# A change to a kernel

A Trainium2 kernel in raw Bass. Each change is traced through the code before it is run; then its result is given, and at the end why.

## The inputs

From the reference program:

~~~python
kernel_name = 'mk_adj_ffn_d1_adj_r2_495cfe'
_drawn_inputs = setup_inputs
def setup_inputs(seed: int=0):
    np.random.seed(seed)
    _w = jnp.asarray
    def _rec_inputs():
        import jax
        import jax.numpy as jnp
        _gk = jax.random.key(seed)
        x = 4.136e-05 + 0.9999 * jax.random.normal(jax.random.fold_in(_gk, 1), (2048, 256), jnp.float32)
        _a = jax.random.bernoulli(jax.random.fold_in(_gk, 2), 0.00195312, (2048, 2048))
        _a = jnp.logical_or(_a, jnp.swapaxes(_a, -1, -2))
        _af = _a.astype(jnp.float32)
        adj = _af
        return (x, adj)
    x, adj = _rec_inputs()
    def _L0_gnn_setup():
        import jax, jax.numpy as jnp
        import numpy as np
        N = 8192
        D_IN = 256
        D_OUT = 256
        AVG_DEG = 32.0
        key = jax.random.key(seed)
        k1, k2, k3, k4 = jax.random.split(key, 4)
        p = AVG_DEG / N
        adjacency = (jax.random.uniform(k1, (N, N)) < p).astype(jnp.float32)
        adjacency = jnp.maximum(adjacency, adjacency.T)
        node_degree = jnp.sum(adjacency, axis=1, keepdims=True) + 1.0
        x = jax.random.normal(k2, (N, D_IN), dtype=jnp.float32)
        W = jax.random.normal(k3, (D_IN, D_OUT), dtype=jnp.float32) * (1.0 / np.sqrt(D_IN))
        b = jax.random.normal(k4, (D_OUT,), dtype=jnp.float32) * 0.01
        return {'x': x, 'adjacency': adjacency, 'node_degree': node_degree, 'W': W, 'b': b}
    _L0_gnn_all = _L0_gnn_setup()
    _L0_gnn_in = {k: v for k, v in _L0_gnn_all.items() if k in ('W', 'b')}
    del _L0_gnn_all
    def _L0_ffn_setup():
        import jax, jax.numpy as jnp
        import numpy as np
        E = 8
        K = 1
        D = 256
        I = 1024
        B, T = (2, 1024)
        key = jax.random.key(seed)
        ks = jax.random.split(key, 7)
        s = 0.02
        x = jax.random.normal(ks[0], (B, T, D), jnp.float32)
        gate_w = jax.random.normal(ks[1], (E, D), jnp.float32) * s
        w1 = jax.random.normal(ks[2], (E, I, D), jnp.float32) * s
        w2 = jax.random.normal(ks[3], (E, D, I), jnp.float32) * s
        w3 = jax.random.normal(ks[4], (E, I, D), jnp.float32) * s
        sw1 = jax.random.normal(ks[5], (I, D), jnp.float32) * s
        sw2 = jax.random.normal(ks[6], (D, I), jnp.float32) * s
        return {'x': x, 'gate_w': gate_w, 'w1': w1, 'w2': w2, 'w3': w3, 'sw1': sw1, 'sw2': sw2}
    _L0_ffn_all = _L0_ffn_setup()
    _L0_ffn_in = {k: v for k, v in _L0_ffn_all.items() if k in ('gate_w', 'w1', 'w2', 'w3', 'sw1', 'sw2')}
    del _L0_ffn_all
    return {'x': x, 'adj': adj, 'L0_gnn_W': _L0_gnn_in['W'], 'L0_gnn_b': _L0_gnn_in['b'], 'L0_ffn_gate_w': _L0_ffn_in['gate_w'], 'L0_ffn_w1': _L0_ffn_in['w1'], 'L0_ffn_w2': _L0_ffn_in['w2'], 'L0_ffn_w3': _L0_ffn_in['w3'], 'L0_ffn_sw1': _L0_ffn_in['sw1'], 'L0_ffn_sw2': _L0_ffn_in['sw2']}
def setup_inputs(seed=0):
    import zlib
    import numpy as np
    out = dict(_drawn_inputs(seed))
    spreads = {}
    factors = {'L0_gnn_b': 8.0}
    for name, (base, spread) in spreads.items():
        noise = np.random.default_rng([zlib.crc32(name.encode()), seed]).standard_normal(out[name].shape)
        drawn = base * np.exp(spread * noise) if base else spread * noise
        out[name] = jnp.asarray(drawn.astype(out[name].dtype))
    for name, factor in factors.items():
        out[name] = (out[name] * factor).astype(out[name].dtype)
    return out
~~~

## The kernel

This version passes the check below. Parts that the changes do not touch are left out, as marked.

~~~python
from contextlib import ExitStack
import concourse.bass as bass
from concourse import mybir
F32 = mybir.dt.float32
F32R = mybir.dt.float32r
BF16 = mybir.dt.bfloat16
I32 = mybir.dt.int32
U32 = mybir.dt.uint32
ALU = mybir.AluOpType
ACT = mybir.ActivationFunctionType
AX_X = mybir.AxisListType.X
P = 128
BANK = 512
EPS = 1e-5
def gnn_moe(nc, x_in, adj_t, w_in, b_in, gate_t, experts, sw1_t, sw2_t, out):
    N, D = x_in.shape
    E = gate_t.shape[1]
    I = sw1_t.shape[1]
    NT = N // P
    KD = D // P
    NI = I // P
    QT = BANK // P
    NQ = NT // QT
    CJ = 2
    NC = NT // CJ
    RAW = 4
    TURN = NT - 4
    AR = 4
    HALF = 2 * P
    NB = 2 * NQ * NI
# ... lines 31 to 38 left out
    IH = I // BANK
    assert KD == 2 and IH == 2 and NT == NQ * QT and RAW % 2 == 0 and NC % RAW == 0
# ... lines 41 to 48 left out
    def place(name, shape, dtype, at=None):
# ... lines 50 to 53 left out
        where = top if at is None else at
# ... lines 55 to 62 left out
    xfT_hi = place("xfT_hi", [P, 2, KD, BANK], F32R)
    xfT_lo = place("xfT_lo", [P, 2, KD, BANK], F32R)
# ... lines 65 to 76 left out
    before = place("before", [P, P], BF16)
    gate_r = place("gate_r", [P, KD, 2 * E], F32R)
    gate_out = place("gate_out", [P, BANK], F32)
# ... lines 80 to 119 left out
    sw1_hi = place("sw1_hi", [P, KD, I], F32R)
    sw1_lo = place("sw1_lo", [P, KD, I], F32R)
    sw2_r = place("sw2_r", [P, NI, 2, D], F32R)
    sil = place("sil", [P, I], F32, sw_at)
    hid = place("hid", [P, I], F32, sw_at)
    hidT_hi = place("hidT_hi", [P, NI, P], F32R, sw_at)
    hidT_lo = place("hidT_lo", [P, NI, P], F32R, sw_at)
# ... lines 127 to 130 left out
    ering = place("ering", [P, 2, 2, WCOL], F32R)
    zz = place("zz", [P, NT, 2, D], F32R, front)
    araw = place("araw", [P, RAW, CJ, BANK], F32, front)
    a_hi = place("a_hi", [P, AR, BANK], F32R, front)
    a_lo = place("a_lo", [P, AR, BANK], F32R, front)
    sw1_raw = place("sw1_raw", [P, KD, I], F32, front)
    sw2_raw = place("sw2_raw", [P, NI, D], F32, front)
    w_raw = place("w_raw", [P, KD, D], F32, front)
    w_hi = place("w_hi", [P, KD, D], F32R, front)
    w_lo = place("w_lo", [P, KD, D], F32R, front)
    bias = place("bias", [P, D], F32, front)
    agg_at = [front[0]]
    xnT_hi = place("xnT_hi", [P, 2, KD, P], F32R, front)
    xnT_lo = place("xnT_lo", [P, 2, KD, P], F32R, front)
    agg = place("agg", [P, QT, D], F32, agg_at)
# ... lines 146 to 152 stand in the diff
    FIRST_ROWS = 3
    STORE_FROM = 3 * EC + ER
    with ExitStack() as ctx:
        bank = [ctx.enter_context(nc.psum_tensor(f"bank{i}", [P, BANK], F32)) for i in range(8)]
        def acc(q, it):
            return bank[(4 if q % 2 else 0) + it]
        def other(q):
            return 0 if q % 2 else 4
        def xf_bank(q, b):
            return bank[other(q + 1) + b]
        def gate_bank(q):
            return bank[4 if q == NQ - 1 else other(q + 1) + 2]
        def logit_in(q):
            return bank[(4, 0, 7, 5)[q]][:, 0:QT * 2 * E]
        def rank_in(q, first, n):
            at = QT * 2 * E + first
            return bank[(4, 0, 7, 5)[q]][:, at:at + n]
        def degree_in(q):
            return bank[other(q) + (3 if q > 0 else 1)][:, 0:QT]
        def up_bank(m):
            stage = min(m // (2 * NI), NQ - 2)
            return bank[(4 if m >= (2 * NQ - 1) * NI else other(stage + 1)) + m % 2]
        def shared_bank(hq, k):
            if hq % 2:
                return acc(min(hq // 2 + 1, NQ - 1), 2 + k)
            return bank[other(min(hq // 2, NQ - 2) + 1) + 2 + k]
        def sem(name):
            return ctx.enter_context(nc.semaphore(name))
        x_loaded = [sem(f"x_loaded{g}") for g in range(NQ)]
        bias_loaded = sem("bias_loaded")
        w_loaded = sem("w_loaded")
        shared_loaded = sem("shared_loaded")
        gate_loaded = sem("gate_loaded")
        adj_loaded = [sem(f"adj_loaded{r}") for r in range(RAW)]
        consts = sem("consts")
        pool_self = sem("pool_self")
# ... lines 189 to 194 stand in the diff
        ln_ready = sem("ln_ready")
        xnT_ps = sem("xnT_ps")
        xnT_hi_ok = sem("xnT_hi_ok")
        xnT_lo_ok = sem("xnT_lo_ok")
        z_ps = sem("z_ps")
        z_hi_ok = sem("z_hi_ok")
        z_ok = sem("z_ok")
        z_copied = sem("z_copied")
        bias_added = sem("bias_added")
        adj_hi_ok = sem("adj_hi_ok")
        adj_lo_ok = sem("adj_lo_ok")
        adj_counted = sem("adj_counted")
        agg_tile = sem("agg_tile")
        agg_sum = sem("agg_sum")
        deg_ps = sem("deg_ps")
        dinv_ok = sem("dinv_ok")
        agg_copied = sem("agg_copied")
        agg_free = sem("agg_free")
        xfT_ps = sem("xfT_ps")
        xfT_hi_ok = sem("xfT_hi_ok")
        xfT_lo_ok = sem("xfT_lo_ok")
# ... lines 216 to 224 left out
        sh_free = sem("sh_free")
# ... lines 226 to 245 left out
        hid_ok = sem("hid_ok")
        hidT_ps = sem("hidT_ps")
        hidT_hi_ok = sem("hidT_hi_ok")
        hidT_lo_ok = sem("hidT_lo_ok")
        steps_done = sem("steps_done")
        y_copied = sem("y_copied")
        y_ok = sem("y_ok")
        token_ok = sem("token_ok")
        x2_stored = sem("x2_stored")
        out_stored = sem("out_stored")
        def two_tiles(xfT, q, b):
            return xfT[:, q % 2, :, b * HALF:(b + 1) * HALF].rearrange("p k (t n) -> p t k n", t=2)
        def raw_at(e, c):
            slot = c % ER if isinstance(e, int) and e < 2 else c
            return slot, eraw[:, slot, :] if slot < ER else eraw_more[:, slot - ER, :]
        def raws_loaded(e, c):
# ... lines 262 to 267 stand in the diff
            if isinstance(s, int) and s == 1:
                return bank[5][:, HALF:HALF + D]
            return bank[7][:, 0:D]
        block = ctx.enter_context(nc.Block())
        @block.sync
        def _(sp):
            def rows_of_x(g):
                sp.dma_start(resid[:, g * QT:(g + 1) * QT, :],
                             x_in[g * QT * P:(g + 1) * QT * P, :].rearrange("(t p) d -> p t d", p=P)
                             ).then_inc(x_loaded[g], 16)
            def chunk(q, c, n):
                if n is not None:
                    sp.wait_ge(adj_lo_ok, (n - RAW + 1) * CJ)
                    sp.wait_ge(adj_counted, (n - RAW + 1) * CJ)
                src = adj_t[c * CJ * P:(c + 1) * CJ * P, bass.ds(q * BANK, BANK)]
                sp.dma_start(araw[:, c % RAW, :, :], src.rearrange("(j p) i -> p j i", p=P)
                             ).then_inc(adj_loaded[c % RAW], 16)
            rows_of_x(0)
            for c in range(NC):
                if c + 1 < NQ:
                    rows_of_x(c + 1)
                chunk(0, c, c if c >= RAW else None)
            with sp.Fori(1, NQ) as q:
                for c in range(NC):
                    chunk(q, c, q * NC + c)
            def rows_of_out(first, last):
                sp.dma_start(out[first * P:last * P, :].rearrange("(t p) d -> p t d", p=P), resid[:, first:last, :]
                             ).then_inc(x2_stored, 16)
            sp.wait_ge(sh_free, NT // 2)
            rows_of_out(0, NT // 2)
            for e in range(E):
                for c in range(EC):
# ... lines 300 to 321 left out
                    if n == STORE_FROM:
                        sp.wait_ge(sh_free, 2 * 2 * NQ)
# ... lines 324 to 328 left out
        def _(pool):
# ... lines 330 to 358 left out
            def adj_lows(q, first, last):
                for j in range(first, last):
                    adj_low(j % (RAW * CJ), q * NT + j)
            def adj_low(u, n):
                pool.wait_ge(adj_hi_ok, n + 1)
                pool.tensor_tensor(a_lo[:, u % AR, :], araw[:, u // CJ, u % CJ, :],
                                   a_hi[:, u % AR, :].bitcast(F32), ALU.subtract).then_inc(adj_lo_ok, 1)
            def first_lows():
                pool.wait_ge(bias_loaded, 16)
                for t in range(NT):
                    adj_low(t % (RAW * CJ), t)
                    pool.wait_ge(z_copied, t + 1)
                    pool.tensor_tensor(norm[:, t, :], norm[:, t, :], bias[:], ALU.add).then_inc(bias_added, 1)
            def shared_lows(first, n):
                if n == 0:
                    return
                def one(u, m):
                    pool.wait_ge(sh_hi, m + 1)
                    pool.tensor_tensor(gel_lo[:, u, :], gel[:, u, :], gel_hi[:, u, :].bitcast(F32),
                                       ALU.subtract).then_inc(sh_lo, 1)
                if n == 2:
                    for u in range(2):
                        one(u, first + u)
                else:
                    with pool.Fori(0, n // 2) as m:
                        for u in range(2):
                            one(u, m * 2 + (first + u))
# ... lines 386 to 391 left out
            def low(e, slot, c, first=False):
                if c * ECW in EP:
                    h = EP.index(c * ECW)
                    if first:
# ... lines 396 to 398 left out
                raw_slot, raw = raw_at(e, c)
                pool.wait_ge(eraw_loaded[raw_slot], raws_loaded(e, c))
                pool.tensor_tensor(ering[:, slot, 1, c * ECW:(c + 1) * ECW], raw,
                                   ering[:, slot, 0, c * ECW:(c + 1) * ECW].bitcast(F32),
                                   ALU.subtract).then_inc(elo_ok, 1)
            def expert(e, slot, last=None, ahead=None, next_at=EC - 3):
                for c in range(EC):
                    static = isinstance(e, int)
                    if c == EC // 4 and last is not None:
                        pool.wait_ge(steps_done, last)
# ... lines 409 to 422 left out
            def scatter(q, first, last):
                pool.wait_ge(pos_ok, q + 1)
                for t in range(q * QT + first, q * QT + last):
# ... lines 426 to 429 left out
            adj_lows(1, 0, AR)
            for q in range(1, NQ):
                adj_lows(q, AR, NT)
                if q >= 2:
                    scatter(q - 2, 0, QT)
                if q < NQ - 1:
                    shared_lows((q - 1) * 2 * NI, NI)
                    for j in range(AR):
                        adj_lows(q + 1, j, j + 1)
                        shared_lows((q - 1) * 2 * NI + NI + j * NI // AR, NI // AR)
            shared_lows(LAST, 2)
            pool.wait_ge(agg_sum, NQ)
            pool.wait_ge(adj_counted, NQ * NT)
            for h in range(3):
                expert_high(0, 0, h, ehi_first)
                shared_lows(LAST + 2 + 2 * h, 2)
            shared_lows(LAST + 8, 2)
            pool.wait_ge(ln_ready, 2 * NT)
            for h in range(3):
                expert_high(1, 1, h)
            for i in range(QT):
                scatter(2, i, i + 1)
                shared_lows(LAST + 10 + 2 * i, 2)
            for i in range(QT):
                scatter(3, i, i + 1)
                shared_lows(LAST + 18 + 2 * i, 2)
# ... lines 456 to 473 left out
        def _(act):
# ... lines 475 to 479 left out
            def stds(k):
                act.wait_ge(var_ready, QT * (k + 1))
                act.activation(std[:], mv[:, :, 1], ACT.Sqrt, bias=eps[:, 0:1]).then_inc(std_ready, 1)
            def xn_high(t):
# ... lines 484 to 486 left out
                act.activation(xnT_hi[:, t % 2], bank[4 + t % 2][:, 0:D].rearrange("p (k n) -> p k n", k=KD),
                               ACT.Copy).then_inc(xnT_hi_ok, 1)
            def z_high(t):
                act.wait_ge(z_ps, t + 1)
                act.activation(zz[:, t, 0, :], bank[6 + t % 2][:, 0:D], ACT.Copy).then_inc(z_hi_ok, 1)
                act.activation(norm[:, t, :], bank[6 + t % 2][:, 0:D], ACT.Copy).then_inc(z_copied, 1)
            def adj_high(u, loads, used):
# ... lines 494 to 496 left out
                act.activation(a_hi[:, u % AR, :], araw[:, u // CJ, u % CJ, :], ACT.Copy).then_inc(adj_hi_ok, 1)
            act.wait_ge(dve_consts, 1)
            load_table(ACT.Sqrt)
            stds(0)
            act.wait_ge(consts, 1)
            act.activation(ident_r[:], ident[:], ACT.Copy).then_inc(split_hi, 1)
            act.wait_ge(w_loaded, 16)
            act.activation(w_hi[:], w_raw[:], ACT.Copy).then_inc(split_hi, 1)
            xn_high(0)
            LATER = (6, 9)
            for t in range(NT):
                if t % QT == 2 and t // QT + 1 < NQ:
                    stds(t // QT + 1)
                if t + 1 < NT:
                    xn_high(t + 1)
                adj_high(t % (RAW * CJ), t // (RAW * CJ) + 1, t - AR + 1 if t >= AR else None)
                z_high(t)
                if t == LATER[0]:
                    act.dma_start(gate_raw[:], gate_t.rearrange("(k p) n -> p k n", p=P)).then_inc(gate_loaded, 16)
                    act.dma_start(sw1_raw[:], sw1_t.rearrange("(k p) n -> p k n", p=P)).then_inc(shared_loaded, 16)
                elif t == LATER[1]:
                    act.dma_start(sw2_raw[:], sw2_t.rearrange("(k p) n -> p k n", p=P)).then_inc(shared_loaded, 16)
            def adj_highs(q, first, last):
                for j in range(first, last):
                    n = q * NT + j
                    adj_high(n % (RAW * CJ), n // (RAW * CJ) + 1, n - AR + 1)
            def copy_sums(q):
                act.wait_ge(agg_sum, q + 1)
                for it in range(QT):
                    act.activation(agg[:, it, :], acc(q, it)[:, 0:D], ACT.Copy).then_inc(agg_copied, 1)
# ... lines 527 to 529 left out
            def xfT_highs(q):
                for b in range(2):
                    act.wait_ge(xfT_ps, 2 * q + b + 1)
                    act.activation(two_tiles(xfT_hi, q, b),
                                   xf_bank(q, b)[:, :].rearrange("p (t k n) -> p t k n", t=2, k=KD),
                                   ACT.Copy).then_inc(xfT_hi_ok, 1)
            def shared_blocks(first, n):
                def one(u, m, early):
                    act.wait_ge(sh_ps, m + 1)
                    if not early:
                        act.wait_ge(sh_lo, m - 1)
                    act.activation(gel[:, u, :], up_bank(first + u)[:, 0:HALF], ACT.Gelu).then_inc(sh_gelu, 1)
                    act.wait_ge(sh_gelu, m + 1)
                    if not early:
                        act.wait_ge(sh_used, m - 1)
                    act.activation(gel_hi[:, u, :], gel[:, u, :], ACT.Copy).then_inc(sh_hi, 1)
                skip = 2 if first == 0 else 0
                for m in range(skip):
                    one(m, m, True)
                if n - skip == 2:
                    for u in range(2):
                        one(u, first + skip + u, False)
                else:
# ... lines 553 to 572 stand in the diff
                copy_sums(q)
                load_table(ACT.Gelu)
                if q == 1:
# ... lines 576 to 584 stand in the diff
            shared_blocks(LAST, STD_AT)
            stds(2 * NQ - 1)
            tanh_of_z(NQ - 2)
            shared_blocks(LAST + STD_AT, XF_AT - STD_AT)
            xfT_highs(NQ - 1)
            shared_blocks(LAST + XF_AT, LATE_TANH_AT - XF_AT)
            tanh_of_z(NQ - 1)
            shared_blocks(LAST + LATE_TANH_AT, 3 * NI - LATE_TANH_AT)
            shared_blocks(LAST + 3 * NI, NI - 2)
            def load_rows(s, u):
                row = act.value_load(step_row[0:1, bass.ds(s, 1)], min_val=0, max_val=SPARE)
                act.dma_start(xs[:, u, :], sorted_x[bass.ds(row, P), :]).then_inc(xs_loaded[u], 16)
            def rows_high(n):
                act.wait_ge(xsT_ps, n)
                act.activation(xsT_hi[:], xsT_in(n - 1).rearrange("p (k n) -> p k n", k=KD), ACT.Copy
                               ).then_inc(xsT_hi_ok, 1)
            def silus(s):
                for h in range(IH):
                    act.wait_ge(up_ps, s * IH + (h + 1))
                    act.activation(sil[:, h * BANK:(h + 1) * BANK], bank[h][:, :], ACT.Silu).then_inc(silu_ok, 1)
            def y_copy(s):
                act.wait_ge(steps_done, s + 2)
                act.activation(y_rows[:, bass.ds(s, 1), :].rearrange("p a d -> p (a d)"), bank[6][:, 0:D],
                               ACT.Copy).then_inc(y_copied, 1)
            def hid_highs(s):
                for h in range(IH):
                    act.wait_ge(hidT_ps, s * IH + (h + 1))
                    act.activation(hidT_hi[:, h * 4:(h + 1) * 4, :],
                                   bank[4 + h][:, :].rearrange("p (k n) -> p k n", n=P), ACT.Copy
# ... lines 614 to 625 left out
            shared_blocks(NB - 2, 2)
# ... lines 627 to 637 left out
        def _(dve):
# ... lines 639 to 644 left out
            dve.memset(eps[:], EPS).then_inc(dve_consts, 1)
            def statistics(tiles_of, first, last):
                for i in range(first, last):
# ... lines 648 to 652 left out
            def variances(tiles_of):
                statistics(tiles_of, 0, QT)
                aggregates()
            def normalize(k, tiles_of, first=0, last=QT):
                if first == 0:
                    dve.wait_ge(std_ready, k + 1)
                    chained(dve.reciprocal(rstd[:], std[:]))
                    settle()
                for i, t in list(enumerate(tiles_of))[first:last]:
                    dve.tensor_scalar(norm[:, t, :], resid[:, t, :], mv[:, i, 0:1], rstd[:, i:i + 1],
                                      ALU.subtract, ALU.mult).then_inc(ln_ready, 1)
            def group(q):
                return range(q * QT, (q + 1) * QT)
            def xn_low(t):
                dve.wait_ge(xnT_hi_ok, t + 1)
                dve.tensor_tensor(xnT_lo[:, t % 2], bank[4 + t % 2][:, 0:D].rearrange("p (k n) -> p k n", k=KD),
                                  xnT_hi[:, t % 2].bitcast(F32), ALU.subtract).then_inc(xnT_lo_ok, 1)
            def z_low(t):
                dve.wait_ge(z_hi_ok, t + 1)
                dve.wait_ge(z_copied, t + 1)
                dve.tensor_tensor(zz[:, t, 1, :], bank[6 + t % 2][:, 0:D], zz[:, t, 0, :].bitcast(F32),
                                  ALU.subtract).then_inc(z_ok, 1)
            def count_chunk(q, r, loads, n, first):
                dve.wait_ge(adj_loaded[r], loads * 16)
                into = count[:, q % 2, :, :]
                if first:
# ... lines 679 to 684 left out
            variances(group(0))
            normalize(0, group(0))
            dve.wait_ge(w_loaded, 16)
            dve.wait_ge(split_hi, 2)
            dve.tensor_tensor(w_lo[:], w_raw[:], w_hi[:].bitcast(F32), ALU.subtract).then_inc(split_lo, 1)
            xn_low(0)
            for t in range(NT):
                if t + 1 < NT:
                    xn_low(t + 1)
                g, i = t // QT + 1, t % QT
                if g < NQ and i == 0:
                    dve.wait_ge(x_loaded[g], 16)
                    dve.wait_ge(ln_ready, g * QT)
                if g < NQ and i < 2:
                    statistics(group(g), 2 * i, 2 * i + 2)
                elif g < NQ:
                    normalize(g, group(g), 2 * (i - 2), 2 * (i - 1))
                z_low(t)
                if g < NQ and i == 1:
                    aggregates()
# ... lines 705 to 719 stand in the diff
                    count_chunk(q, c % RAW, n // RAW + 1, n, c == 0)
            def inverse_degree(q):
                dve.wait_ge(deg_ps, q + 1)
                chained(dve.tensor_scalar(deg[:], degree_in(q), 1.0, None, ALU.max))
                settle()
                dve.reciprocal(dinv2[:], deg[:]).then_inc(dinv_ok, 1)
            def first_products(q):
                dve.wait_ge(dinv_ok, q + 1)
                dve.wait_ge(bias_added, (q + 1) * QT)
                for it, t in enumerate(group(q)):
                    dve.wait_ge(agg_copied, q * QT + it + 1)
                    low = acc(q, it)[:, D:2 * D]
                    chained(dve.scalar_tensor_tensor(low, low, dinv2[:, it:it + 1], norm[:, t, :], ALU.mult, ALU.add))
            def finish_gnn(q):
                settle()
# ... lines 735 to 739 left out
                for it, t in enumerate(group(q)):
                    dve.scalar_tensor_tensor(resid[:, t, :], acc(q, it)[:, D:2 * D], 0.0, resid[:, t, :],
                                             ALU.max, ALU.add).then_inc(agg_free, 1)
                dve.wait_ge(agg_free, (q + 1) * QT)
            def xfT_lows(q):
                for b in range(2):
                    dve.wait_ge(xfT_hi_ok, 2 * q + b + 1)
                    dve.tensor_tensor(two_tiles(xfT_lo, q, b),
                                      xf_bank(q, b)[:, :].rearrange("p (t k n) -> p t k n", t=2, k=KD),
                                      two_tiles(xfT_hi, q, b).bitcast(F32),
                                      ALU.subtract).then_inc(xfT_lo_ok, 1)
            def copy_gate(q):
                dve.wait_ge(gate_ps, q + 1)
                dve.tensor_copy(gate_out[0:2 * E, :], gate_bank(q)[0:2 * E, :]).then_inc(gate_copied, 1)
            def logits(q):
                def part(w):
                    return logit_in(q).rearrange("p (t n) -> p t n", t=QT)[:, :, w * E:(w + 1) * E]
                at = logit[:, q * QT:(q + 1) * QT, :]
                dve.wait_ge(logit_ps, q + 1)
                chained(dve.tensor_copy(at, part(1)))
                settle()
                dve.tensor_tensor(at, part(0), at, ALU.add).then_inc(logit_ok, 1)
            def add_shared(hq):
                dve.wait_ge(sh_used, (hq + 1) * NI)
# ... lines 764 to 767 left out
                for k in range(2):
                    dve.tensor_tensor(resid[:, hq * 2 + k, :], shared_bank(hq, k)[:, D:2 * D],
                                      resid[:, hq * 2 + k, :], ALU.add).then_inc(sh_free, 1)
# ... lines 771 to 777 left out
            def choose(q):
                at = logit[:, q * QT:(q + 1) * QT, :]
                less = e_less[:, 0:QT, :]
                dve.wait_ge(logit_ok, q + 1)
                step(dve.tensor_reduce(top1[:], at, AX_X, ALU.max))
                step(dve.tensor_tensor(hot[:], at, over_e(top1[:]), ALU.is_equal))
# ... lines 784 to 787 left out
                dve.tensor_tensor(weight[:, 0, :], top1[:], top1[:], ALU.subtract).then_inc(z_top_ok, 1)
            def read_ranks(q):
                dve.wait_ge(rank_ps, q + 1)
                step(dve.tensor_tensor(r_a[:], rank_in(q, 0, QT * E).rearrange("p (t e) -> p t e", e=E),
                                       per_e(rank_base[:], QT), ALU.add))
                dve.tensor_tensor(rank_base[:], rank_in(q, QT * E, E), rank_base[:], ALU.add).then_inc(rank_read, 1)
            def place_rows(q):
                dve.wait_ge(rank_read, q + 1)
                step(dve.tensor_tensor(r_a[:], r_a[:], hot[:], ALU.mult))
                chained(dve.tensor_reduce(pos_f[:], r_a[:], AX_X, ALU.add))
                dve.wait_ge(tanh_ok, q + 1)
                step(dve.tensor_scalar(weight[:, 2, :], weight[:, 1, :], -1.0, 1.0, ALU.mult, ALU.add))
                step(dve.reciprocal(weight[:, 2, :], weight[:, 2, :]))
                step(dve.scalar_tensor_tensor(weight[:, 2, :], weight[:, 1, :], 1.0, weight[:, 2, :],
                                              ALU.add, ALU.mult))
                step(dve.reciprocal(weight[:, 1, :], weight[:, 2, :]))
# ... lines 804 to 827 stand in the diff
                    read_ranks(q - 1)
# ... lines 829 to 839 stand in the diff
                if c * ECW in EP:
                    dve.wait_ge(ehi_first[EP.index(c * ECW)], 16)
                dve.wait_ge(eraw_loaded[c % ER], (c // ER + 1) * 16)
                dve.tensor_tensor(ering[:, 0, 1, c * ECW:(c + 1) * ECW], eraw[:, c % ER, :],
                                  ering[:, 0, 0, c * ECW:(c + 1) * ECW].bitcast(F32),
                                  ALU.subtract).then_inc(elo_ok, 1)
            for c in range(EARLY):
                low_chunk(c)
            copy_gate(NQ - 1)
            logits(NQ - 1)
            choose(NQ - 1)
            add_shared(2 * (NQ - 2))
            read_ranks(NQ - 1)
            place_rows(NQ - 1)
            settle()
            dve.tensor_copy(fill_row[:], rank_base[:]).then_inc(counted, 1)
            step(dve.tensor_tensor(counts[:], rank_base[:], first_row[:], ALU.subtract))
# ... lines 857 to 875 left out
            def rows_low(n, u):
                dve.wait_ge(xsT_hi_ok, n)
                dve.tensor_tensor(xsT_lo[:], xsT_in(n - 1).rearrange("p (k n) -> p k n", k=KD),
                                  xsT_hi[:].bitcast(F32), ALU.subtract).then_inc(xsT_lo_ok, 1)
# ... lines 880 to 882 left out
            dve.wait_ge(sh_used, LAST + DVE_AT)
            for m in range(LAST + DVE_AT, NB):
# ... lines 885 to 887 left out
                dve.tensor_tensor(gel_lo[:, m % 2, :], gel[:, m % 2, :], gel_hi[:, m % 2, :].bitcast(F32),
                                  ALU.subtract).then_inc(sh_lo, 1)
                if m == LAST + DVE_AT:
                    add_shared(2 * NQ - 2)
            def hids(s, u):
                for h in range(IH):
                    dve.wait_ge(silu_ok, s * IH + (h + 1))
                    dve.scalar_tensor_tensor(hid[:, h * BANK:(h + 1) * BANK], bank[2 + h][:, :],
                                             xs[:, u, D + 1:D + 2],
                                             sil[:, h * BANK:(h + 1) * BANK], ALU.mult, ALU.mult
                                             ).then_inc(hid_ok, 1)
            def hid_lows(s):
                for h in range(IH):
                    dve.wait_ge(hidT_hi_ok, s * IH + (h + 1))
                    dve.tensor_tensor(hidT_lo[:, h * 4:(h + 1) * 4, :],
                                      bank[4 + h][:, :].rearrange("p (k n) -> p k n", n=P),
                                      hidT_hi[:, h * 4:(h + 1) * 4, :].bitcast(F32), ALU.subtract
                                      ).then_inc(hidT_lo_ok, 1)
            def y_add(s):
                dve.wait_ge(y_copied, s + 1)
                y = y_rows[:, bass.ds(s, 1), :].rearrange("p a d -> p (a d)")
                dve.tensor_tensor(y, bank[6][:, D:2 * D], y, ALU.add).then_inc(y_ok, 1)
# ... lines 910 to 926 left out
        def _(pe):
# ... lines 928 to 931 left out
            def keep_clock_up(n):
                for _ in range(n):
                    pe.transpose(bank[0][:, 0:P], ident[:], ident[:])
            def xn_transpose(t):
                pe.wait_ge(ln_ready, t + 1)
                if t >= 2:
                    pe.wait_ge(xnT_lo_ok, t - 1)
                transposes(bank[4 + t % 2], norm[:, t, :]).then_inc(xnT_ps, 1)
            def z_tile(t):
# ... lines 941 to 945 left out
                for k in range(KD):
                    for a, w in ((xnT_hi, w_hi), (xnT_lo, w_hi), (xnT_hi, w_lo)):
                        ins = pe.matmul(bank[6 + t % 2][:, 0:D], a[:, t % 2, k, :], w[:, k, :],
# ... lines 949 to 951 left out
            def agg_part(q, j, s, n, first=False):
                pe.wait_ge(adj_lo_ok, n + 1)
                zt = zz[:, bass.ds(j, 1), :, :].rearrange("p a h d -> p (a h d)")
                for it in range(QT):
                    if first and q == 1 and it == 1:
                        pe.wait_ge(dinv_ok, 1)
                    if first and q >= 2 and it == 0:
                        pe.wait_ge(agg_free, (q - 1) * QT)
                    if first and q >= 2 and it == 2:
                        pe.wait_ge(sh_free, (2 * (q - 2) + 1) * 2)
                    pe.matmul(acc(q, it)[:, :], a_hi[:, s, it * P:(it + 1) * P], zt,
                              start=first, stop=False)
# ... lines 964 to 971 left out
            def degrees(q):
                pe.wait_ge(adj_counted, (q + 1) * NT)
                for it in range(QT):
                    for j in range(CJ):
                        ins = pe.matmul(degree_in(q)[:, it:it + 1], count[:, q % 2, j, it * P:(it + 1) * P],
                                        ones[:, 0:1], start=j == 0, stop=j == CJ - 1)
                ins.then_inc(deg_ps, 1)
# ... lines 979 to 981 left out
            pe.wait_ge(split_lo, 1)
            for t in range(NT):
# ... lines 984 to 986 left out
                if t >= 2:
                    pe.wait_ge(z_ok, t - 1)
                    agg_part(0, t - 2, (t - 2) % AR, t - 2, t == 2)
            for t in range(NT - 2, NT):
                pe.wait_ge(z_ok, t + 1)
                agg_part(0, t, t % AR, t)
            degrees(0)
            pe.wait_ge(z_copied, NT)
            agg_end(0)
            def agg_quarter(q):
                for u in range(AR):
                    agg_part(q, u, u, q * NT + u, u == 0)
                with pe.Fori(1, TURN // AR) as c:
                    for u in range(AR):
                        agg_part(q, c * AR + u, u, c * AR + (q * NT + u))
# ... lines 1002 to 1011 stand in the diff
                if 0 < q < NQ - 1:
                    pe.wait_ge(pos_ok, q)
                for it in range(QT):
                    t = q * QT + it
                    pe.wait_ge(ln_ready, NT + t + 1)
                    ins = transposes(xf_bank(q, it // 2)[:, (it % 2) * D:(it % 2 + 1) * D], norm[:, t, :])
                    if it % 2:
                        ins.then_inc(xfT_ps, 1)
            def gate(q):
                if 0 < q < NQ - 1:
                    pe.wait_ge(sh_free, 2 * q * 2)
                pe.wait_ge(xfT_lo_ok, 2 * q + 2)
                n = 0
                for k in range(KD):
                    for a in (xfT_hi, xfT_lo):
# ... lines 1027 to 1030 left out
            def gate_back(q):
                pe.wait_ge(gate_copied, q + 1)
                pe.wait_ge(agg_free, min(q + 2, NQ) * QT)
                for it in range(QT):
                    ins = pe.transpose(logit_in(q)[:, it * 2 * E:(it + 1) * 2 * E],
                                       gate_out[0:2 * E, it * P:(it + 1) * P], ident[0:2 * E, 0:2 * E])
                ins.then_inc(logit_ps, 1)
            def shared_up(m):
                hq, ib = m // NI, m % NI
# ... lines 1040 to 1042 left out
                if m == (2 * NQ - 1) * NI:
                    pe.wait_ge(pos_ok, NQ)
                n = 0
                for k in range(KD):
                    for w, a in ((sw1_hi, xfT_hi), (sw1_hi, xfT_lo), (sw1_lo, xfT_hi)):
# ... lines 1048 to 1052 left out
            def shared_down(m):
                hq, ib = m // NI, m % NI
                if ib == 0 and hq % 2:
                    pe.wait_ge(agg_free, QT * min(hq // 2 + 2, NQ))
                    pe.wait_ge(rank_read, min(hq // 2 + 1, NQ - 1))
                    if hq == 2 * NQ - 1:
                        pe.wait_ge(sh_free, (hq - 1) * 2)
                elif ib == 0:
                    pe.wait_ge(gate_copied, min(hq // 2 + 1, NQ - 1))
                    pe.wait_ge(dinv_ok, min(hq // 2 + 2, NQ))
                    if hq > 0:
                        pe.wait_ge(sh_free, (hq if hq < 2 * (NQ - 1) else hq - 1) * 2)
                pe.wait_ge(sh_lo, m + 1)
                for k in range(2):
                    pe.matmul(shared_bank(hq, k)[:, :], gel_hi[:, m % 2, k * P:(k + 1) * P],
                              sw2_r[:, ib, :, :].rearrange("p h d -> p (h d)"), start=ib == 0, stop=False)
                    ins = pe.matmul(shared_bank(hq, k)[:, 0:D], gel_lo[:, m % 2, k * P:(k + 1) * P],
                                    sw2_r[:, ib, 0, :], start=False, stop=ib == NI - 1)
                ins.then_inc(sh_used, 1)
            def shared(first, n, between={}, to_end=True):
                for m in range(first, first + n + (2 if to_end else 0)):
                    if m - first in between:
                        between[m - first]()
                    if m < first + n:
                        shared_up(m)
                    if m >= first + 2:
                        shared_down(m - 2)
            def ranks(q):
                pe.wait_ge(hot_ok, q + 1)
                for it in range(QT):
                    into = rank_in(q, it * E, E)
                    pe.matmul(into, before[:], hot_b[:, q * QT + it, :], start=True, stop=it == 0)
                    for t in range(it):
                        pe.matmul(into, ones[:], hot_b[:, q * QT + t, :], start=False, stop=t == it - 1)
                for t in range(QT):
                    ins = pe.matmul(rank_in(q, QT * E, E), ones[:], hot_b[:, q * QT + t, :],
                                    start=t == 0, stop=t == QT - 1)
                ins.then_inc(rank_ps, 1)
            def rows_transpose(s, u, loads):
                pe.wait_ge(xs_loaded[u], loads * 16)
# ... lines 1093 to 1103 stand in the diff
                chunks = pe.value_load(step_chunks[0:1, bass.ds(s, 1)], min_val=EUP, max_val=E * EC)
                slot = pe.value_load(step_slot[0:1, bass.ds(s, 1)], min_val=0, max_val=1)
                pe.wait_ge(elo_ok, chunks)
                pe.wait_ge(xsT_lo_ok, s + 1)
                for h in range(IH):
                    if not isinstance(s, int) or s > 0:
                        pe.wait_ge(hid_ok, s * IH + (h - 1))
                    for w in range(2):
                        n = 0
                        for k in range(KD):
                            at = (w * KD + k) * I + h * BANK
                            for a, part in ((xsT_hi, 0), (xsT_lo, 0), (xsT_hi, 1)):
                                ins = pe.matmul(bank[2 * w + h][:, :], a[:, k, :],
                                                ering[:, bass.ds(slot, 1), part, at:at + BANK].rearrange(
                                                    "p a n -> p (a n)"),
# ... lines 1119 to 1121 left out
            def hid_transposes(s):
                for h in range(IH):
# ... lines 1124 to 1126 left out
                    for k in range(NI // IH):
                        ins = pe.transpose(bank[4 + h][:, k * P:(k + 1) * P],
                                           hid[:, h * BANK + k * P:h * BANK + (k + 1) * P], ident[:])
                    ins.then_inc(hidT_ps, 1)
            def down(s):
# ... lines 1132 to 1136 left out
                for k in range(NI):
                    if k % (NI // IH) == 0:
                        pe.wait_ge(hidT_lo_ok, s * IH + (k // (NI // IH) + 1))
                    w2 = ering[:, bass.ds(slot, 1), :, W2AT + k * D:W2AT + (k + 1) * D].rearrange("p a h n -> p (a h) n")
                    pe.matmul(bank[6][:, :], hidT_hi[:, k, :], w2, start=k == 0, stop=False)
                    ins = pe.matmul(bank[6][:, 0:D], hidT_lo[:, k, :],
                                    ering[:, bass.ds(slot, 1), 0, W2AT + k * D:W2AT + (k + 1) * D].rearrange(
                                        "p a n -> p (a n)"),
                                    start=False, stop=k == NI - 1)
                ins.then_inc(steps_done, 1)
            pe.wait_ge(routed, 1)
            pe.wait_ge(sh_free, 2 * (2 * NQ - 1))
# ... lines 1149 to 1151 left out
            pe.transpose(bank[4][:, 0:P], ident[:], ident[:]).then_inc(steps_done, 1)
            rows_transpose(1, 1, 1)
            hid_transposes(0)
            def one_step(s, u, loads):
                up(s)
                if u == 1:
                    pe.wait_ge(sh_free, 2 * 2 * NQ)
                if loads is not None:
                    rows_transpose(s + 1, (u + 1) % XR, loads)
                else:
                    pe.transpose(bank[7][:, 0:P], ident[:], ident[:]).then_inc(xsT_ps, 1)
# ... lines 1163 to 1198 left out
~~~

## The check

Each version is built for the chip and then run in the instruction-level simulator with its race detector on. The run must end, and the outputs must be finite and agree with the reference within bounds. A version can fail by a data race, a semaphore race, a deadlock, NaN or inf, wrong values, a read of memory that it has not written, or a refusal by the build. The simulator fills memory that was never written with NaN and refuses most reads of bytes that still belong to an earlier tile.

## Change 1, to the kernel above

~~~diff
--- before.py
+++ after.py
@@ -146,7 +146,7 @@
     count = place("count", [P, 2, CJ, BANK], BF16, front)
     assert front[0] <= top[0], (front[0], top[0])
     LAST = (NQ - 2) * 2 * NI
-    EARLY_RANKS_AT, STD_AT, THIRD_RANKS_AT, XF_AT, GATE_AT, RANKS_AT = 9, 8, 7, 10, 13, 16
+    EARLY_RANKS_AT, STD_AT, THIRD_RANKS_AT, XF_AT, GATE_AT, RANKS_AT = 9, 8, 9, 10, 13, 16
     LATE_TANH_AT = 16
     DVE_AT = 26
     EARLY, MORE = 4, 8
@@ -189,6 +189,8 @@
         dve_consts = sem("dve_consts")
         split_hi = sem("split_hi")
         split_lo = sem("split_lo")
+        sw_hi_ok = sem("sw_hi_ok")
+        sw_lo_ok = sem("sw_lo_ok")
         dve_self = sem("dve_self")
         var_ready = sem("var_ready")
         std_ready = sem("std_ready")
@@ -262,6 +264,13 @@
             if isinstance(e, int) and e < 2:
                 return (e * (EC // ER) + (c // ER + 1)) * 16
             return e * 16 + ((2 * (EC // ER) - 1) * 16 if c < ER else -16)
+        def shared_piece(i, sw1, sw2):
+            if i < 4:
+                return sw1[:, i // 2, (i % 2) * BANK:(i % 2 + 1) * BANK]
+            return sw2[:, 2 * (i - 4):2 * (i - 3)]
+        def piece_bank(i):
+            at = bank[2 + i % 2][:, :]
+            return at if i < 4 else at.rearrange("p (a n) -> p a n", a=2)
         def xsT_in(s):
             if isinstance(s, int) and s == 0:
                 return bank[1][:, 0:D]
@@ -553,20 +562,29 @@
                     with act.Fori(0, (n - skip) // 2) as m:
                         for u in range(2):
                             one(u, m * 2 + (first + skip + u), False)
-            def split_shared():
+            def split_gate():
                 act.wait_ge(gate_loaded, 16)
-                act.wait_ge(dve_consts, 1)
                 act.activation(gate_r[:, :, 0:E], gate_raw[:], ACT.Copy).then_inc(split_hi, 1)
-                act.wait_ge(shared_loaded, 32)
-                act.activation(sw1_hi[:], sw1_raw[:], ACT.Copy).then_inc(split_hi, 1)
-                act.activation(sw2_r[:, :, 0, :], sw2_raw[:], ACT.Copy).then_inc(split_hi, 1)
+            def shared_piece_high(i):
+                if i == 0:
+                    act.wait_ge(shared_loaded, 32)
+                    act.wait_ge(agg_free, QT)
+                if i >= 2:
+                    act.wait_ge(sw_lo_ok, i - 1)
+                raw = shared_piece(i, sw1_raw, sw2_raw)
+                act.activation(piece_bank(i), raw, ACT.Copy)
+                act.activation(shared_piece(i, sw1_hi, sw2_r[:, :, 0, :]), raw, ACT.Copy).then_inc(sw_hi_ok, 1)
             adj_highs(1, 0, AR)
             copy_sums(0)
             for q in range(1, NQ):
                 if q == 1:
-                    split_shared()
-                adj_highs(q, AR, TURN)
-                stds(NQ + q - 1)
+                    split_gate()
+                for j in range(AR, TURN):
+                    adj_highs(q, j, j + 1)
+                    if q == 1:
+                        shared_piece_high(j - AR)
+                    if j == TURN - 3:
+                        stds(NQ + q - 1)
                 adj_highs(q, TURN, TURN + AR - 1)
                 xfT_highs(q - 1)
                 adj_highs(q, TURN + AR - 1, NT)
@@ -576,9 +594,8 @@
                     act.wait_ge(consts, 2)
                     act.dma_start(sorted_x[SPARE:SPARE + P, :], pad_row[:]).then_inc(filled, 16)
                 if q < NQ - 1:
-                    shared_blocks((q - 1) * 2 * NI, NI // 2)
+                    shared_blocks((q - 1) * 2 * NI, NI)
                     tanh_of_z(q - 1)
-                    shared_blocks((q - 1) * 2 * NI + NI // 2, NI // 2)
                     for j in range(AR):
                         adj_highs(q + 1, j, j + 1)
                         shared_blocks((q - 1) * 2 * NI + NI + j * NI // AR, NI // AR)
@@ -705,15 +722,16 @@
                 if t % CJ == CJ - 1:
                     c = t // CJ
                     count_chunk(0, c % RAW, c // RAW + 1, c, c == 0)
-            def split_shared():
+            def split_gate():
                 dve.wait_ge(split_hi, 3)
                 dve.tensor_tensor(gate_r[:, :, E:2 * E], gate_raw[:], gate_r[:, :, 0:E].bitcast(F32),
                                   ALU.subtract).then_inc(split_lo, 1)
-                dve.wait_ge(split_hi, 5)
-                dve.tensor_tensor(sw1_lo[:], sw1_raw[:], sw1_hi[:].bitcast(F32), ALU.subtract
-                                  ).then_inc(split_lo, 1)
-                dve.tensor_tensor(sw2_r[:, :, 1, :], sw2_raw[:], sw2_r[:, :, 0, :].bitcast(F32),
-                                  ALU.subtract).then_inc(split_lo, 1)
+            def shared_pieces(first, last):
+                for i in range(first, last):
+                    dve.wait_ge(sw_hi_ok, i + 1)
+                    dve.tensor_tensor(shared_piece(i, sw1_lo, sw2_r[:, :, 1, :]), piece_bank(i),
+                                      shared_piece(i, sw1_hi, sw2_r[:, :, 0, :]).bitcast(F32),
+                                      ALU.subtract).then_inc(sw_lo_ok, 1)
             def count_chunks(q, first, last):
                 for c in range(first, last):
                     n = q * NC + c
@@ -804,24 +822,38 @@
                 step(dve.tensor_tensor(rows[:, q * QT:(q + 1) * QT, D + 1], weight[:, 1, :], weight[:, 2, :], ALU.mult))
                 dve.tensor_copy(pos[:, q * QT:(q + 1) * QT], pos_f[:]).then_inc(pos_ok, 1)
             inverse_degree(0)
+            count_chunks(1, 0, 1)
             first_products(0)
             finish_gnn(0)
             dve.wait_ge(consts, 11)
             for q in range(1, NQ):
-                count_chunks(q, 0, RAW)
+                count_chunks(q, 1 if q == 1 else 0, 2)
                 if q > 1:
                     dve.wait_ge(ln_ready, NT + (q - 1) * QT)
                 variances(group(q - 1))
+                count_chunks(q, 2, 3)
                 if q == 1:
-                    split_shared()
+                    split_gate()
+                    shared_pieces(0, 2)
+                count_chunks(q, 3, RAW)
                 normalize(NQ + q - 1, group(q - 1))
-                count_chunks(q, RAW, NC - 2)
+                if q == 1:
+                    shared_pieces(2, 4)
+                count_chunks(q, RAW, RAW + 1)
+                if q == 1:
+                    shared_pieces(4, 6)
+                count_chunks(q, RAW + 1, NC - 2)
+                if q == 1:
+                    shared_pieces(6, 8)
                 xfT_lows(q - 1)
                 count_chunks(q, NC - 2, NC)
+                copy_gate(q - 1)
                 inverse_degree(q)
                 first_products(q)
-                copy_gate(q - 1)
                 finish_gnn(q)
+                if q == NQ - 1:
+                    dve.wait_ge(ln_ready, NT + q * QT)
+                    variances(group(q))
                 logits(q - 1)
                 if q < NQ - 1:
                     choose(q - 1)
@@ -829,11 +861,9 @@
                     place_rows(q - 1)
                     add_shared(2 * (q - 1))
                     add_shared(2 * (q - 1) + 1)
-            dve.wait_ge(ln_ready, NT + (NQ - 1) * QT)
             choose(NQ - 2)
-            variances(group(NQ - 1))
+            normalize(2 * NQ - 1, group(NQ - 1))
             read_ranks(NQ - 2)
-            normalize(2 * NQ - 1, group(NQ - 1))
             place_rows(NQ - 2)
             xfT_lows(NQ - 1)
             def low_chunk(c):
@@ -1002,10 +1032,6 @@
                 xf_transposes(q - 1)
                 for j in range(TURN, NT):
                     agg_part(q, j, j % AR, q * NT + j)
-                pe.wait_ge(xfT_lo_ok, 2 * q)
-                if q > 1:
-                    pe.wait_ge(sh_free, 4 * (q - 1))
-                degrees(q)
                 agg_end(q)
             def xf_transposes(q):
                 pe.wait_ge(agg_free, (q + 1) * QT)
@@ -1093,11 +1119,13 @@
                 transposes(xsT_in(s), xs[:, u, 0:D]).then_inc(xsT_ps, 1)
             for q in range(1, NQ):
                 agg_quarter(q)
-                pe.wait_ge(split_lo, 4)
+                pe.wait_ge(split_lo, 2)
+                pe.wait_ge(sw_lo_ok, 8)
                 gate(q - 1)
+                degrees(q)
                 if q < NQ - 1:
                     shared((q - 1) * 2 * NI, 2 * NI, {6: lambda: gate_back(q - 1), EARLY_RANKS_AT: lambda: ranks(q - 1)})
-            shared(LAST, 4 * NI, {5: lambda: gate_back(NQ - 2), THIRD_RANKS_AT: lambda: ranks(NQ - 2),
+            shared(LAST, 4 * NI, {6: lambda: gate_back(NQ - 2), THIRD_RANKS_AT: lambda: ranks(NQ - 2),
                                   XF_AT: lambda: xf_transposes(NQ - 1), GATE_AT: lambda: gate(NQ - 1), GATE_AT + 1: lambda: gate_back(NQ - 1),
                                   RANKS_AT: lambda: ranks(NQ - 1), 4 * NI - 1: lambda: rows_transpose(0, 0, 1)}, False)
             def up(s):
~~~

### Trace

1. Hunks in order.
- Constants: THIRD_RANKS_AT goes from 7 to 9.
- New semaphores `sw_hi_ok` and `sw_lo_ok`.
- New helpers `shared_piece(i, ...)` (eight pieces of 512 columns) and `piece_bank(i)` (bank 2 or 3).
- ACT: `split_shared` becomes `split_gate` plus `shared_piece_high(i)`. The loop over j in 4..11 interleaves `adj_highs`, pieces and `stds`.
- ACT: `shared_blocks` is one run of NI before `tanh_of_z`.
- DVE: `split_gate` and `shared_pieces`. Count chunks are spread out, `copy_gate` moves ahead of `inverse_degree`, the last `variances` moves into the loop, and the last `normalize` goes before `read_ranks`.
- PE: `degrees(q)` moves after `gate(q-1)` and two waits go. The split waits become `split_lo` 2 and `sw_lo_ok` 8, and `gate_back(NQ-2)` moves from 5 to 6.

2. Numbers. x is (2048, 256), so NT=16, KD=2, QT=4, NQ=4, CJ=2, NC=8, TURN=12, AR=4, RAW=4. sw1_t has 1024 columns, so NI=8, IH=2 and LAST=32.

3. Piece shapes. Pieces 0..3 cover `sw1[:, i // 2, ...]` as [P,512]. Pieces 4..7 cover `sw2[:, 0:2]` up to `sw2[:, 6:8]` as [P,2,256]. The bank view has the same shapes. ACT writes fp32 to PSUM and DVE takes one PSUM input, both of which the Trainium skill's PSUM page allows. Coverage is complete.

4. Are banks 2 and 3 free at piece 0? They are acc(0,2) and acc(0,3), last read by `finish_gnn(0)`. `act.wait_ge(agg_free, QT)` orders that. In q=1 the sums go to banks 4..7 and xf uses banks 0 and 1. gate_bank(0) is bank 2 and degree_in(1) is bank 3; both are written by PE after `pe.wait_ge(sw_lo_ok, 8)`. Their placement is clean.

5. Early `count_chunks(1, 0, 1)`. It needs adj_loaded[0] at 3*16, the load of n=8. SP issues that load after adj_lo_ok 10 and adj_counted 10, both met by the q=0 work. It writes count[:, 1], a buffer that q=0 does not use. The count body is partly left out, and its order by n is unchanged.

6. Removed PE waits. `xfT_lo_ok` 2q is now met inside `gate(q-1)`, which waits for 2*(q-1)+2 = 2q. `sh_free` 4(q-1) equals gate(q-1)'s 2*(q-1)*2 for q=2 and q=3. For q=1 it did not exist. Banks 3, 7, 3 for degrees 1, 2, 3 are therefore guarded.

7. Do ACT and DVE meet properly in q=1? ACT runs `split_gate()`, then for each j: `adj_highs(q, j, j + 1)`, `shared_piece_high(j - AR)`, and at `j == TURN - 3` = 9, `stds(NQ + q - 1)` = stds(4).
- j=4: piece 0, needs shared_loaded 32 and agg_free 4.
- j=5: piece 1, no further wait.
- j=6: piece 2, waits sw_lo_ok 1.
- j=7: piece 3, waits sw_lo_ok 2.
- j=8: piece 4, waits sw_lo_ok 3.
- j=9: piece 5, waits sw_lo_ok 4, and only then stds(4).

8. DVE in q=1: count chunk 1, `variances(group(0))`, chunk 2, `split_gate()`, `shared_pieces(0, 2)`, chunk 3, `normalize(4, group(0))`, then `shared_pieces(2, 4)`. After pieces 0 and 1, sw_lo_ok is 2. `normalize` begins with `dve.wait_ge(std_ready, k + 1)`, here 5.

9. Can std_ready be 5 already? Its increments come one per `stds(k)` call. ACT has run stds(0) and stds(1), stds(2), stds(3) at t=2, 6, 10, which makes 4. At t=14, `t // QT + 1 < NQ` is 4 < 4, false. The fifth is stds(4), behind piece 5. So DVE stays in `normalize(4)` until ACT passes pieces 4 and 5.

10. Can sw_lo_ok reach 3 otherwise? It is a new semaphore, incremented only in `shared_pieces`. The third increment belongs to i=2, in `shared_pieces(2, 4)`, after `normalize` in DVE program order. ACT at j=8 waits for 3 and cannot reach j=9. The two engines wait on each other: ACT for sw_lo_ok 3 (held 2), DVE for std_ready 5 (held 4). No timing breaks this.

11. Is the stall reached? Chunk 3 of q=1 (n=11) is loaded after adj_lo_ok 16 and adj_counted 16, both reached in q=0, so DVE gets past it. On ACT, a_hi reuse at j=8 needs earlier a_hi slots consumed by PE. PE's first sums for q=1 wait on dinv_ok 1, done. Even if ACT stalled sooner, stds(4) would still be missing.

12. Remaining places. Moving `variances(group(3))` into the loop waits ln_ready 28, reached by normalize(6). The last `normalize` before `read_ranks(2)` needs stds(7), behind ACT blocks 32..39. Those need sh_used 38 at most, given at PE index 7, ahead of ranks at index 9. `copy_gate` before `inverse_degree` matches PE's gate before degrees. None of these adds a fault.

13. Weighing. The banks and the moved PE waits hold. The cycle of steps 7 to 10 lies in fixed program order on two in-order queues and is certain on every schedule, early in q=1. No race or bad read was found before it. The forecast is a deadlock between ACT's `sw_lo_ok` wait at piece 4 and DVE's `std_ready` wait in normalize(4).

Verdict before the run: it deadlocks (chance of passing: 3 in 100).

### Result

The version deadlocked.

~~~text
DeadlockException: Deadlock detected!
simulate(): machine quiescent with 21 timeline(s) still parked — deadlock:
  core 0 I-1595: parked on SemWait { wait: SyncWait { sync_type: semaphore, id: 118, ant_name: Some("sw_lo_ok"), wait_mode: sem_ge_imm, wait_value: Some(3), wait_reg: None }, receive_overhead_ns: 8 }
  core 0 I-165: parked on SemWait { wait: SyncWait { sync_type: semaphore, id: 132, ant_name: Some("adj_lo_ok"), wait_mode: sem_ge_reg, wait_value: None, wait_reg: Some("SP_tmp_162") }, receive_overhead_ns: 0 }
  core 0 I-2543: parked on SemWait { wait: SyncWait { sync_type: semaphore, id: 121, ant_name: Some("std_ready"), wait_mode: sem_ge_imm, wait_value: Some(5), wait_reg: None }, receive_overhead_ns: 7 }
[cut]
~~~

## Trying a fix

Steps 7 to 10 found it: I-1595 is ACT's `sw_lo_ok` 3 wait at piece 4, and I-2543 is `normalize(4)` waiting for `std_ready` 5. Pieces 2 and 3 must precede that normalize. Reordering DVE affects only q=1; moving `stds` would shift every quarter.

~~~diff
--- before.py
+++ after.py
@@ -837,7 +837,7 @@
                     shared_pieces(0, 2)
                 count_chunks(q, 3, RAW)
-                normalize(NQ + q - 1, group(q - 1))
                 if q == 1:
                     shared_pieces(2, 4)
+                normalize(NQ + q - 1, group(q - 1))
                 count_chunks(q, RAW, RAW + 1)
                 if q == 1:
~~~

Pieces 2 and 3 need only `sw_lo_ok` 1 and 2, so DVE raises it to 4. ACT then passes pieces 4 and 5, and `stds(4)` finds `var_ready` 20. Chunk 12, needed at j=8 and j=9, requires `adj_counted` 18, already given by chunk 8. Pieces 6 and 7 follow pieces 4 and 5. The main remaining risk is a race in the early count or the piece banks. Chance of passing: 83 in 100.

The patched version passed the check.

The pass confirms that the cycle is gone; the patched version was not run on a chip. The patch cures it, keeps the split into pieces, and gives up the placing of pieces 2 and 3 after `normalize(4)`. "must precede that normalize" is too strong: `stds(4)` ahead of piece 4 would also break the cycle. "would shift every quarter" is false: the loop holds stds(4) to stds(6), not stds(7). No hunk was tested alone. The try's counts of `adj_counted` 18 and `var_ready` 20 rest on increments in left-out lines, inferred from the waits that are printed.

## Why change 1 failed

A wait can end only if its increment does not stand, in program order, behind another wait that depends on it. Before the change the split ran one way: ACT copied the high parts with no wait for DVE's low parts, so `stds(4)` was not behind DVE's split. The two reused banks added the return wait, and with it the lead limit of two pieces.

A chip would hang too (not run). The Trainium skill's page on debugging hangs lists unsatisfiable semaphore waits as a cause.

The trace in hindsight. The forecast of a deadlock was right, and steps 7 to 10 decided it: the message prints both awaited values, while the held values come from the code. Step 5 rests partly on the left-out part of the counting body, which does not bear on the cycle. The result settles step 11's doubt whether the stall is reached. The patched version's pass, with the same code elsewhere, settles for the check the bank reuse of step 4, the dropped PE waits of step 6 and the reordered tail of step 12.

To carry over. When work split into pieces passes between in-order engines with a limited lead, and other waits sit among the pieces, write the program orders side by side and check that no wait's increment stands behind a wait that can itself end only after the first one. An increment behind a wait that ends independently is safe.
